# A change to a kernel

A Trainium2 kernel in Tile for eight cores. Each change is traced through the code before it is run; then its result is given, and at the end why.

## The reference

~~~python
import numpy as np
import jax
import jax.numpy as jnp
def _softmax(x, axis=-1):
    return jax.nn.softmax(x, axis=axis)
def _gelu(x):
    return jax.nn.gelu(x, approximate=True)
def _silu(x):
    return jax.nn.silu(x)
def _sigmoid(x):
    return jax.nn.sigmoid(x)
def _layernorm(x, axis=-1, eps=1e-5):
    m = jnp.mean(x, axis=axis, keepdims=True)
    v = jnp.var(x, axis=axis, keepdims=True)
    return (x - m) / jnp.sqrt(v + eps)
def _scatter_add(tgt, idx, src, axis=0):
    return tgt.at[idx].add(src)
def _segment_sum(src, seg, n):
    return jax.ops.segment_sum(src, seg, n)
kernel_name = 'mk_conv_preact_d1_conv_nchw64_8447ec'
def setup_float32(seed: int = 0):
    np.random.seed(seed)
    _w = jnp.asarray
    def _rec_inputs():
        import jax
        import jax.numpy as jnp
        _gk = jax.random.key(0)
        x = -0.0009438 + 1 * jax.random.normal(jax.random.fold_in(_gk, 1), (2, 64, 96, 96), jnp.float32)
        return x
    x = _rec_inputs()
    def _L0_conv_setup():
        import jax, jax.numpy as jnp
        import numpy as np
        C = 64
        def conv1x1(x, w, b):
            return jnp.einsum('bchw,oc->bohw', x, w) + b[None, :, None, None]
        key = jax.random.key(0)
        ks = jax.random.split(key, 7)
        B, H, W = (2, 96, 96)
        s = 1.0 / np.sqrt(C)
        return {'frame': jax.random.normal(ks[0], (B, C, H, W), dtype=jnp.float32), 'theta_w': jax.random.uniform(ks[1], (C, C), jnp.float32, -s, s), 'theta_b': jax.random.uniform(ks[2], (C,), jnp.float32, -s, s), 'phi_w': jax.random.uniform(ks[3], (C, C), jnp.float32, -s, s), 'phi_b': jax.random.uniform(ks[4], (C,), jnp.float32, -s, s), 'W_w': jax.random.uniform(ks[5], (C, C), jnp.float32, -s, s), 'W_b': jax.random.uniform(ks[6], (C,), jnp.float32, -s, s)}
    _L0_conv_all = _L0_conv_setup()
    _L0_conv_in = {k: v for k, v in _L0_conv_all.items() if k in ('theta_w', 'theta_b', 'phi_w', 'phi_b', 'W_w', 'W_b', )}
    del _L0_conv_all
    return {
        "x": x,
        "L0_conv_theta_w": _L0_conv_in["theta_w"],
        "L0_conv_theta_b": _L0_conv_in["theta_b"],
        "L0_conv_phi_w": _L0_conv_in["phi_w"],
        "L0_conv_phi_b": _L0_conv_in["phi_b"],
        "L0_conv_W_w": _L0_conv_in["W_w"],
        "L0_conv_W_b": _L0_conv_in["W_b"],
    }
def reference_float32(x, L0_conv_theta_w, L0_conv_theta_b, L0_conv_phi_w, L0_conv_phi_b, L0_conv_W_w, L0_conv_W_b):
    import jax
    import jax.numpy as jnp
    def _L0_conv_ref(frame, theta_w, theta_b, phi_w, phi_b, W_w, W_b):
        import jax, jax.numpy as jnp
        import numpy as np
        C = 64
        def conv1x1(x, w, b):
            return jnp.einsum('bchw,oc->bohw', x, w) + b[None, :, None, None]
        B, Cc, H, Wd = frame.shape
        N = H * Wd
        x = conv1x1(frame, theta_w, theta_b).reshape(B, Cc, N).transpose(0, 2, 1)
        y = conv1x1(frame, phi_w, phi_b).reshape(B, Cc, N)
        scores = jnp.einsum('bnc,bcm->bnm', x, y)
        attn = jax.nn.softmax(scores, axis=1)
        z = jnp.einsum('bnm,bnc->bmc', attn.transpose(0, 2, 1).transpose(0, 2, 1), x)
        z = jnp.einsum('bnm,bmc->bnc', attn, x)
        z = z.transpose(0, 2, 1).reshape(B, Cc, H, Wd)
        return conv1x1(z, W_w, W_b)
    def _gn(v, G=32, eps=1e-5):
        B_, C_, H_, W_ = v.shape
        g = v.reshape(B_, G, C_ // G, H_, W_)
        m = jnp.mean(g, axis=(2, 3, 4), keepdims=True)
        s = jnp.var(g, axis=(2, 3, 4), keepdims=True)
        return ((g - m) / jnp.sqrt(s + eps)).reshape(v.shape)
    def _ln_c(v, eps=1e-6):
        m = jnp.mean(v, axis=1, keepdims=True)
        s = jnp.var(v, axis=1, keepdims=True)
        return (v - m) / jnp.sqrt(s + eps)
    def _ln_t(v, eps=1e-5):
        m = jnp.mean(v, axis=-1, keepdims=True)
        s = jnp.var(v, axis=-1, keepdims=True)
        return (v - m) / jnp.sqrt(s + eps)
    def _to_tokens(v):
        B_, C_, H_, W_ = v.shape
        return v.reshape(B_, C_, H_ * W_).transpose(0, 2, 1)
    def _from_tokens(t, like):
        B_, C_, H_, W_ = like.shape
        return t.transpose(0, 2, 1).reshape(B_, C_, H_, W_)
    x = x + _L0_conv_ref(_gn(x), L0_conv_theta_w, L0_conv_theta_b, L0_conv_phi_w, L0_conv_phi_b, L0_conv_W_w, L0_conv_W_b)
    return x
_drawn_inputs = setup_float32
def setup_float32(seed=0):
    import zlib
    import numpy as np
    out = dict(_drawn_inputs(seed))
    spreads = {}
    factors = {}
    for name, (base, spread) in spreads.items():
        noise = np.random.default_rng([zlib.crc32(name.encode()), seed]).standard_normal(out[name].shape)
        drawn = base * np.exp(spread * noise) if base else spread * noise
        out[name] = jnp.asarray(drawn.astype(out[name].dtype))
    for name, factor in factors.items():
        out[name] = (out[name] * factor).astype(out[name].dtype)
    return out
def setup_inputs():
    return {k: jnp.asarray(v).astype(jnp.bfloat16) for k, v in setup_float32(0).items()}
def reference(**inputs):
    out = reference_float32(**{k: v.astype(jnp.float32) for k, v in inputs.items()})
    return jax.tree.map(lambda v: v.astype(jnp.bfloat16), out)
~~~

## The kernel

This version passes the check below.

~~~python
from concourse import bass, mybir
FP32 = mybir.dt.float32
BF16 = mybir.dt.bfloat16
I32 = mybir.dt.int32
ACT = mybir.ActivationFunctionType
ALU = mybir.AluOpType
AX = mybir.AxisListType
PE = mybir.EngineType.PE
ACTE = mybir.EngineType.Activation
DVE = mybir.EngineType.DVE
POOL = mybir.EngineType.Pool
NB = 2
C = 64
N = 9216
HN = N // 2
NQ = N // 8
HQ = NQ // 2
ST = 8
NST = N // (128 * ST)
EPS = 1e-5
VLAG = 5
FLAG = 6
ALAG = 10
NE = 8
PIECES = [[(0, 0, 512, 0, 0, 0), (0, 512, 512, 1, 0, 1), (0, 1024, 128, 2, 0, 0), (1, 0, 128, 2, 128, 0)],
          [(1, 128, 512, 0, 0, 1), (1, 640, 512, 1, 0, 0)]]
SPAN = [(0, 1280), (1280, 2304)]
PIECES3 = [[(0, 0, 512, 0, 0, 0), (0, 512, 512, 1, 0, 1), (0, 1024, 128, 2, 0, 0)],
           [(1, 0, 512, 0, 0, 1), (1, 512, 512, 1, 0, 0)],
           [(1, 1024, 128, 0, 0, 0)]]
SPAN3 = [(0, 1152), (1152, 2176), (2176, 2304)]
def input_shard_spec():
    return {}
def kernel(tc, ins, outs):
    nc = tc.nc
    x = ins["x"]
    tw, tb = ins["L0_conv_theta_w"], ins["L0_conv_theta_b"]
    pw, pb = ins["L0_conv_phi_w"], ins["L0_conv_phi_b"]
    ww, wb = ins["L0_conv_W_w"], ins["L0_conv_W_b"]
    out = outs[0]
    xf = x.rearrange("b c h w -> b c (h w)")
    of = out.rearrange("b c h w -> b c (h w)")
    groups8 = [list(range(8))]
    with tc.sbuf_pool(name="const", bufs=1) as cp, \
         tc.sbuf_pool(name="small", bufs=3) as sp, \
         tc.sbuf_pool(name="ebuf", bufs=1) as ep, \
         tc.psum_pool(name="ps", bufs=1) as pp:
        def ctile(shape, dt, name):
            return cp.tile(shape, dt, name=name)
        xq = [ctile([128, HQ], BF16, f"xq{b}") for b in range(NB)]
        xd = [ctile([128, NQ], BF16, f"xd{b}") for b in range(NB)]
        xr = [ctile([128, HN], BF16, f"xr{b}") for b in range(NB)]
        wts = ctile([C, 3, C], BF16, "wts")
        bia = ctile([C, 2], BF16, "bia")
        wbb = ctile([128, 1], BF16, "wbb")
        pid = nc.sync.partition_id()
        no = nc.sync.snap(pid * NQ)
        no2 = nc.sync.snap(pid * NQ + HQ)
        def load_q(b):
            nc.sync.dma_start(out=xq[b][0:C, :], in_=xf[b, :, bass.ds(no, HQ)])
            nc.sync.dma_start(out=xq[b][C:128, :], in_=xf[b, :, bass.ds(no2, HQ)])
        def load_d(b):
            for h in range(2):
                nc.sync.dma_start(out=xd[b][h * C:(h + 1) * C, :], in_=xf[b, :, bass.ds(no, NQ)])
        def load_r(b, lo, hi):
            for h in range(2):
                nc.scalar.dma_start(out=xr[b][h * C:(h + 1) * C, lo:hi], in_=xf[b, :, h * HN + lo: h * HN + hi])
        load_q(0)
        load_r(0, 0, 512)
        load_d(0)
        nc.gpsimd.dma_start(out=wts[:, 0, :], in_=tw[:, :])
        nc.gpsimd.dma_start(out=wts[:, 1, :], in_=pw[:, :])
        nc.gpsimd.dma_start(out=bia[:, 1:2], in_=pb[:].rearrange("(c o) -> c o", o=1))
        nc.gpsimd.dma_start(out=wts[:, 2, :], in_=ww[:, :])
        nc.gpsimd.dma_start(out=bia[:, 0:1], in_=tb[:].rearrange("(c o) -> c o", o=1))
        for h in range(2):
            nc.gpsimd.dma_start(out=wbb[h * C:(h + 1) * C, :], in_=wb[:].rearrange("(c o) -> c o", o=1))
        ri = ctile([128, 128], I32, "ri")
        ci = ctile([128, 128], I32, "ci")
        rj = ctile([128, 128], I32, "rj")
        cj = ctile([128, 128], I32, "cj")
        eq = ctile([128, 128], FP32, "eq")
        gmat = ctile([128, 128], FP32, "gmat")
        cmat = ctile([128, 128], FP32, "cmat")
        bmask = ctile([128, 128], FP32, "bmask")
        idd = ctile([C, 2, C], BF16, "idd")
        half = ctile([128, 1], FP32, "half")
        tbb = ctile([128, 128], BF16, "tbb")
        wT8 = ctile([128, 8, C], BF16, "wT8")
        SB = [pp.tile([128, 3, 512], FP32, name="SA"), pp.tile([128, 2, 512], FP32, name="SB")]
        Z0 = pp.tile([128, 512], FP32, name="Z0")
        Z1t = pp.tile([128, HQ - 512], FP32, name="Z1")
        U = pp.tile([128, 512], FP32, name="U")
        V = U
        Z1 = Z1t[:]
        d_ = [dict() for _ in range(NB)]
        def stats_local(b):
            st = ctile([128, 2, 6], FP32, f"st{b}")
            for k in range(2):
                nc.vector.bn_stats(out=st[:, k, :], in_=xq[b][:, k * (HQ // 2):(k + 1) * (HQ // 2)])
            al = ctile([128, 8, 12], FP32, f"stall{b}")
            with tc.collective(replica_groups=groups8, shared_outs=[al[:]], sems=1) as cc:
                inc = cc.remote_dma_broadcast_einops(al[:], st[:].rearrange("p a b -> p (a b)"),
                                                     remote_sem=cc.sems[0], repeat="R p f -> S p R f")
                cc.wait_inc(cc.sems[0], inc, acquire=[al[:]])
            d_[b]["stall"] = al
        def stats_a(b):
            d = d_[b]
            mv = ctile([128, 2], FP32, f"mv{b}")
            nc.vector.bn_aggr(out=mv[:], in_=d["stall"][:].rearrange("p a b -> p (a b)"))
            nc.vector.scalar_tensor_tensor(out=mv[:, 1:2], in0=mv[:, 0:1], scalar=mv[:, 0:1],
                                           in1=mv[:, 1:2], op0=ALU.mult, op1=ALU.add)
            d["mv"] = mv
        def stats_b(b):
            nc.tensor.matmul(V[:, 0:2], lhsT=gmat[:], rhs=d_[b]["mv"][:], start=True, stop=True)
            nc.tensor.matmul(V[:, 2:3], lhsT=cmat[:], rhs=d_[b]["mv"][:, 0:1], start=True, stop=True)
        def stats_c(b):
            gs = ctile([128, 3], FP32, f"gs{b}")
            nc.vector.tensor_copy(out=gs[:], in_=V[:, 0:3])
            var = ctile([128, 1], FP32, f"var{b}")
            nc.vector.tensor_mul(var[:], gs[:, 0:1], gs[:, 0:1])
            nc.vector.tensor_sub(var[:], gs[:, 1:2], var[:])
            nc.vector.tensor_scalar(out=var[:], in0=var[:], scalar1=0.0, scalar2=EPS, op0=ALU.max, op1=ALU.add)
            rstd = ctile([128, 1], FP32, f"rstd{b}")
            nc.gpsimd.tensor_tensor(out=rstd[:], in0=var[:], in1=half[:], op=ALU.pow)
            d_[b].update(gs=gs, rstd=rstd, xc=ctile([128, NQ], BF16, f"xc{b}"))
        def center_m(b, lo, hi, eng):
            sl = xr[b][:, lo:hi]
            eng.tensor_scalar(out=sl, in0=sl, scalar1=d_[b]["gs"][:, 0:1], scalar2=None, op0=ALU.subtract)
        def center_n(b, lo, hi, eng):
            eng.tensor_scalar(out=d_[b]["xc"][:, lo:hi], in0=xd[b][:, lo:hi], scalar1=d_[b]["gs"][:, 2:3],
                              scalar2=None, op0=ALU.subtract)
        def scale_u(b):
            al = ctile([128, 2, 128], BF16, f"al{b}")
            nc.vector.tensor_scalar(out=al[:], in0=mt0[:], scalar1=d_[b]["rstd"][:], scalar2=None, op0=ALU.mult)
            d_[b].update(al=al, u=ctile([128, 2, HN], BF16, f"u{b}"))
        def scale_v(b):
            pr = ctile([128, 128], BF16, f"pr{b}")
            nc.vector.tensor_scalar(out=pr[:], in0=pt0[:], scalar1=d_[b]["rstd"][:], scalar2=None, op0=ALU.mult)
            d_[b]["pr"] = pr
        def u_both(b, lo, hi):
            d = d_[b]
            w = hi - lo
            for k in range(2):
                nc.tensor.matmul(U[:, k * w:(k + 1) * w], lhsT=d["al"][:, k, :], rhs=xr[b][:, lo:hi],
                                 start=True, stop=True)
            nc.vector.tensor_scalar(out=d["u"][:, :, lo:hi], in0=U[:, 0:2 * w].rearrange("p (k w) -> p k w", k=2),
                                    scalar1=cst[:], scalar2=d["rstd"][:], op0=ALU.add, op1=ALU.mult)
        def u_stage(b, s):
            d = d_[b]
            sl = slice(s * 512, (s + 1) * 512)
            nc.tensor.matmul(U[:], lhsT=d["al"][:, 0, :], rhs=xr[b][:, sl], start=True, stop=True)
            nc.vector.tensor_scalar(out=d["u"][:, 0, sl], in0=U[:], scalar1=cst[:], scalar2=d["rstd"][:],
                                    op0=ALU.add, op1=ALU.mult)
            for h in range(2):
                nc.sync.dma_start(out=d["u"][(1 - h) * C:(2 - h) * C, 1, sl], in_=d["u"][h * C:(h + 1) * C, 0, sl])
        def v_stage(b, s):
            nc.tensor.matmul(V[:], lhsT=tbb[:], rhs=wT8[:].rearrange("p a b -> p (a b)"), start=True, stop=False)
            for j in range(4):
                lo = s * 512 + j * 128
                nc.tensor.matmul(V[:, j * 128:(j + 1) * 128], lhsT=xr[b][:, lo:lo + 128], rhs=d_[b]["pr"][:],
                                 start=False, stop=(j == 3))
        free = list(range(NE))
        ebuf = {}
        extra = ctile([128, 4], FP32, "extra")
        sums = {}
        land = {}
        vts = {}
        def scores(b, s, t, acc):
            d = d_[b]
            pair = t // 2
            if t % 4 == 0:
                jb = free.pop(0)
                ebuf[b, s, t // 4] = (jb, ep.tile([128, 4, NQ], BF16, name=f"e{jb}"))
            if t == 0:
                sums[b, s] = sp.tile([128, ST], FP32, name="sums")
            e = ebuf[b, s, t // 4][1]
            ef = e[:].rearrange("p a b -> p (a b)")
            off = (pair % 2) * 2 * NQ
            col = (s * 4 + pair) * 128
            steps = [t % 2] if not acc else ([0] if t % 2 == 0 else [1, 2])
            for k in steps:
                sb = SB[k % 2]
                lo, hi = (SPAN3 if acc else SPAN)[k]
                for h, c0, w, bank, bc, r in (PIECES3 if acc else PIECES)[k]:
                    nc.tensor.matmul(sb[:, bank, bc:bc + w],
                                     lhsT=d["u"][r * C:(r + 1) * C, int(r != h), col:col + 128],
                                     rhs=d["xc"][r * C:(r + 1) * C, c0:c0 + w], start=True, stop=True)
                kw = {}
                if acc:
                    dst = sums[b, s][:, t:t + 1] if k < 2 else extra[:, pair:pair + 1]
                    kw = dict(accum_out=dst)
                nc.scalar.activation(out=ef[:, off + lo:off + hi],
                                     in_=sb[:].rearrange("p a b -> p (a b)")[:, 0:hi - lo], func=ACT.Exp, **kw)
            if acc and t % 2 == 1:
                nc.vector.tensor_add(sums[b, s][:, t:t + 1], sums[b, s][:, t:t + 1], extra[:, pair:pair + 1])
        def tree(b, s, q, levels, prev=None):
            prev = ebuf[b, s, q][1][:] if prev is None else prev
            for lv in levels:
                w = NQ >> (lv + 1)
                nxt = sp.tile([128, 4, w], BF16, name=f"tree{lv}", bufs=1)
                nc.vector.tensor_tensor(out=nxt[:], in0=prev[:, :, 0:w], in1=prev[:, :, w:2 * w], op=ALU.add)
                prev = nxt[:]
            if levels[-1] == 3:
                nc.vector.reduce_sum(out=sums[b, s][:, q * 4:q * 4 + 4], in_=prev, axis=AX.X)
            return prev
        def gather_sums(b, s):
            L = ctile([128, 8, ST], FP32, f"land{b}_{s}")
            with tc.collective(replica_groups=groups8, shared_outs=[L[:]], sems=1) as cc:
                inc = cc.remote_dma_broadcast_einops(L[:], sums[b, s][:], remote_sem=cc.sems[0],
                                                     repeat="R p f -> S p R f")
                cc.wait_inc(cc.sems[0], inc, acquire=[L[:]])
            land[b, s] = L
        def normalise(b, s):
            tot = sp.tile([128, ST], FP32, name="tot")
            nc.vector.reduce_sum(out=tot[:], in_=land[b, s][:].rearrange("p r t -> p t r"), axis=AX.X)
            rec = sp.tile([128, ST], FP32, name="rec")
            nc.vector.reciprocal(out=rec[:], in_=tot[:])
            vt = sp.tile([128, ST, C], BF16, name="vt")
            nc.vector.tensor_tensor(out=vt[:], in0=V[:].rearrange("p (t c) -> p t c", t=ST),
                                    in1=rec[:].unsqueeze(2).to_broadcast([128, ST, C]), op=ALU.mult)
            vts[b, s] = vt
        def av(b, s, t):
            first, last = (s == 0 and t == 0), (s == NST - 1 and t == ST - 1)
            jb, e = ebuf[b, s, t // 4]
            for zt, lo, hi in ((Z0[:], 0, 512), (Z1, 512, HQ)):
                for h in range(2):
                    nc.tensor.matmul(zt[h * C:(h + 1) * C, :], lhsT=vts[b, s][:, t, :],
                                     rhs=e[:, t % 4, h * HQ + lo:h * HQ + hi], start=first, stop=last)
            if t % 4 == 3:
                free.append(jb)
        mine = [ctile([128, HQ], BF16, f"mine{b}") for b in range(NB)]
        every = [ctile([128, 8, HQ], BF16, f"every{b}") for b in range(NB)]
        def evac(b):
            for zt, lo, hi in ((Z0[:], 0, 512), (Z1, 512, HQ)):
                nc.vector.scalar_tensor_tensor(out=mine[b][:, lo:hi], in0=zt, scalar=wbd[:], in1=xq[b][:, lo:hi],
                                               op0=ALU.add, op1=ALU.add)
        def deliver(b):
            with tc.collective(replica_groups=groups8, shared_outs=[every[b][:]], sems=1) as cc:
                inc = cc.remote_dma_broadcast_einops(every[b][:], mine[b][:], remote_sem=cc.sems[0],
                                                     repeat="R P F -> S P R F")
                cc.wait_inc(cc.sems[0], inc, acquire=[every[b][:]])
            for h in range(2):
                nc.sync.dma_start(
                    out=of[b].rearrange("c (r f) -> c r f", r=8)[:, :, h * HQ:(h + 1) * HQ],
                    in_=every[b][h * C:(h + 1) * C, :, :])
        with tc.manual_schedule(engines={PE, ACTE, DVE, POOL}):
            nc.gpsimd.iota(ri[:], [[0, 128]], base=0, channel_multiplier=1)
            nc.gpsimd.iota(ci[:], [[1, 128]], base=0, channel_multiplier=0)
            nc.scalar.preload_act_table(ACT.Exp)
            stats_local(0)
            nc.vector.memset(half[:], -0.5)
            nc.vector.tensor_scalar(out=rj[:], in0=ri[:], scalar1=63, scalar2=None, op0=ALU.bitwise_and)
            nc.vector.tensor_scalar(out=cj[:], in0=ci[:], scalar1=63, scalar2=None, op0=ALU.bitwise_and)
            nc.vector.tensor_tensor(out=eq[:], in0=rj[:], in1=cj[:], op=ALU.is_equal)
            nc.vector.tensor_scalar(out=cmat[:], in0=eq[:], scalar1=0.5, scalar2=None, op0=ALU.mult)
            nc.vector.tensor_scalar(out=rj[:], in0=rj[:], scalar1=1, scalar2=None, op0=ALU.logical_shift_right)
            nc.vector.tensor_scalar(out=cj[:], in0=cj[:], scalar1=1, scalar2=None, op0=ALU.logical_shift_right)
            nc.vector.tensor_tensor(out=eq[:], in0=rj[:], in1=cj[:], op=ALU.is_equal)
            nc.vector.tensor_scalar(out=gmat[:], in0=eq[:], scalar1=0.25, scalar2=None, op0=ALU.mult)
            nc.vector.tensor_tensor(out=idd[:, 0, :], in0=ri[0:C, 0:C], in1=ci[0:C, 0:C], op=ALU.is_equal)
            nc.vector.tensor_copy(out=idd[:, 1, :], in_=idd[:, 0, :])
            nc.vector.tensor_scalar(out=rj[:], in0=ri[:], scalar1=64, scalar2=None, op0=ALU.bitwise_and)
            nc.vector.tensor_scalar(out=cj[:], in0=ci[:], scalar1=64, scalar2=None, op0=ALU.bitwise_and)
            nc.vector.tensor_tensor(out=bmask[:], in0=rj[:], in1=cj[:], op=ALU.is_equal)
            nc.vector.memset(tbb[:], 0.0)
            nc.vector.memset(wT8[:], 0.0)
            mt0 = ctile([128, 2, 128], FP32, "mt0")
            pt0 = ctile([128, 128], FP32, "pt0")
            wtd = ctile([C, 2, 2, C], BF16, "wtd")
            cst = ctile([128, 1], FP32, "cst")
            wbd = ctile([128, 1], FP32, "wbd")
            nc.vector.tensor_copy(out=wtd[:, 0], in_=wts[:, 0, :].unsqueeze(1).to_broadcast([C, 2, C]))
            nc.vector.tensor_copy(out=wtd[:, 1], in_=wts[:, 1, :].unsqueeze(1).to_broadcast([C, 2, C]))
            thd = wtd[:, 0].rearrange("p a b -> p (a b)")
            phd = wtd[:, 1].rearrange("p a b -> p (a b)")
            nc.tensor.matmul(U[:, 0:128], lhsT=phd, rhs=thd, start=True, stop=True)
            nc.vector.tensor_tensor(out=mt0[:, 0, :], in0=U[:, 0:128], in1=bmask[:], op=ALU.mult)
            nc.vector.tensor_tensor(out=mt0[:, 1, :], in0=U[:, 0:128], in1=mt0[:, 0, :], op=ALU.subtract)
            nc.tensor.matmul(V[:, 0:1], lhsT=thd, rhs=bia[:, 1:2], start=True, stop=True)
            nc.vector.tensor_copy(out=cst[:], in_=V[:, 0:1])
            stats_a(0)
            stats_b(0)
            stats_c(0)
            center_m(0, 0, 512, nc.vector)
            center_n(0, 0, NQ, nc.vector)
            scale_u(0)
            u_both(0, 0, 128)
            load_r(0, 512, 2560)
            load_r(0, 2560, HN)
            load_q(1)
            load_d(1)
            def setup(slot):
                if slot == 0:
                    u_both(0, 128, 320)
                    u_both(0, 320, 512)
                    center_m(0, 512, 2560, nc.vector)
                    center_m(0, 2560, HN, nc.vector)
                elif slot == 1:
                    u_stage(0, 1)
                elif slot == 2:
                    nc.tensor.matmul(U[0:C, 0:128], lhsT=wts[:, 2, :], rhs=idd[:].rearrange("p a b -> p (a b)"),
                                     start=True, stop=True)
                    nc.vector.tensor_copy(
                        out=wT8[0:C].rearrange("p (a b) c -> p a (b c)", a=4),
                        in_=U[0:C, 0:128].unsqueeze(1).to_broadcast([C, 4, 128]))
                    nc.vector.tensor_copy(out=tbb[0:C, :], in_=bia[:, 0:1].to_broadcast([C, 128]))
                elif slot == 3:
                    nc.tensor.matmul(U[:, 0:128], lhsT=thd, rhs=wT8[0:C, 0:2, :].rearrange("p a b -> p (a b)"),
                                     start=True, stop=True)
                    nc.vector.tensor_tensor(out=pt0[:], in0=U[:, 0:128], in1=bmask[:], op=ALU.mult)
                    scale_v(0)
                    nc.vector.tensor_copy(out=wbd[:], in_=wbb[:])
                elif slot == 14:
                    stats_local(1)
                    load_r(1, 0, HN)
                elif slot == 20:
                    stats_a(1)
                elif slot == 23:
                    stats_b(1)
                elif slot == 24:
                    stats_c(1)
                elif slot == 30:
                    center_n(1, 0, HQ, nc.gpsimd)
                    center_n(1, HQ, NQ, nc.gpsimd)
                    scale_u(1)
                elif slot == 39:
                    scale_v(1)
                elif slot in (28, 29, 36, 37, 38, 44, 45, 46, 47):
                    k = (28, 29, 36, 37, 38, 44, 45, 46, 47).index(slot)
                    center_m(1, k * 512, (k + 1) * 512, nc.gpsimd)
            todo = []
            slot = 0
            def at(when, fn):
                todo.append((when, fn))
            def run():
                todo.sort(key=lambda e: e[0])
                due = [f for w, f in todo if w <= slot]
                todo[:] = [(w, f) for w, f in todo if w > slot]
                for f in due:
                    f()
            for b in range(NB):
                for s in range(NST):
                    lastst = b == NB - 1 and s == NST - 1
                    for t in range(ST):
                        acc = lastst and t >= 4
                        scores(b, s, t, acc)
                        setup(slot)
                        run()
                        if t == 1 and not (b == 0 and s == 0):
                            nb, ns = (b, s + 1) if s + 1 < NST else (b + 1, 0)
                            if nb < NB:
                                u_stage(nb, ns)
                        slot += 1
                        if t % 4 == 3 and not acc:
                            head = tree(b, s, t // 4, [0])
                            at(slot, lambda b=b, s=s, q=t // 4, p=head: tree(b, s, q, [1, 2, 3], p))
                    base = slot
                    at(base, lambda b=b, s=s: gather_sums(b, s))
                    at(base + VLAG, lambda b=b, s=s: v_stage(b, s))
                    at(base + FLAG, lambda b=b, s=s: normalise(b, s))
                    for t in range(ST):
                        at(base + ALAG + (t // 2) * 2, lambda b=b, s=s, t=t: av(b, s, t))
                    if s == NST - 1:
                        at(base + ALAG + ST - 2, lambda b=b: evac(b))
                        at(base + ALAG + ST - 1, lambda b=b: deliver(b))
            while todo:
                run()
                slot += 1
~~~

## The check

Each version is built for the chip and then run in the instruction-level simulator with its race detector on. The run must end, and the outputs must be finite and agree with the reference within bounds. A version can fail by a data race, a semaphore race, a deadlock, NaN or inf, wrong values, a read of memory that it has not written, or a refusal by the build. The simulator fills memory that was never written with NaN and refuses most reads of bytes that still belong to an earlier tile. Tile gives a tile its slot at its first write; tiles of one tag take their slots in the order in which the code first writes them, while other ready work may be reordered; a deadlock over slots is found when the kernel is built.

## Change 1, to the kernel above

~~~diff
--- before.py
+++ after.py
@@ -316,18 +316,18 @@
                     load_r(1, 0, HN)
                 elif slot == 20:
                     stats_a(1)
-                elif slot == 23:
+                elif slot == 27:
                     stats_b(1)
-                elif slot == 24:
+                elif slot == 28:
                     stats_c(1)
-                elif slot == 30:
+                elif slot == 31:
                     center_n(1, 0, HQ, nc.gpsimd)
                     center_n(1, HQ, NQ, nc.gpsimd)
                     scale_u(1)
                 elif slot == 39:
                     scale_v(1)
-                elif slot in (28, 29, 36, 37, 38, 44, 45, 46, 47):
-                    k = (28, 29, 36, 37, 38, 44, 45, 46, 47).index(slot)
+                elif slot in (36, 37, 38, 44, 45, 46, 47, 52, 53):
+                    k = (36, 37, 38, 44, 45, 46, 47, 52, 53).index(slot)
                     center_m(1, k * 512, (k + 1) * 512, nc.gpsimd)
             todo = []
             slot = 0
@@ -360,9 +360,9 @@
                     at(base + VLAG, lambda b=b, s=s: v_stage(b, s))
                     at(base + FLAG, lambda b=b, s=s: normalise(b, s))
                     for t in range(ST):
-                        at(base + ALAG + (t // 2) * 2, lambda b=b, s=s, t=t: av(b, s, t))
+                        at(base + ALAG + (t // (3 if s == NST - 1 else 2)) * 2, lambda b=b, s=s, t=t: av(b, s, t))
                     if s == NST - 1:
-                        at(base + ALAG + ST - 2, lambda b=b: evac(b))
+                        at(base + ALAG + ST - 3, lambda b=b: evac(b))
                         at(base + ALAG + ST - 1, lambda b=b: deliver(b))
             while todo:
                 run()
~~~

### Trace

1. The diff, hunk by hunk.
- `stats_b(1)` moves from slot 23 to 27. It writes V, the same tile as U, columns 0 to 2, on PE.
- `stats_c(1)` moves from 24 to 28. It reads V and creates `gs1`, `var1`, `rstd1` and `xc1`.
- `center_n(1, ...)` and `scale_u(1)` move from 30 to 31. They touch `xd[1]`, `xc1`, `al1` and `u1`.
- The nine `center_m(1, ...)` slots become 36, 37, 38, 44, 45, 46, 47, 52, 53. They touch `xr[1]` in place on Pool.
- `av` for `s == NST - 1` is placed at `base + 10 + (t // 3) * 2`. It touches Z0, Z1, `ebuf`, `vts` and `free`.
- `evac` moves from `base + 16` to `base + 15`. It reads Z0 and Z1 and writes `mine[b]`. `deliver` stays at `base + 17`.

2. Slot numbers. NST = 9216 / 1024 = 9 and ST = 8, so batch 0 takes slots 0 to 71 and batch 1 takes 72 to 143. Inside a slot the order is `scores`, `setup(slot)`, `run()`, then `u_stage` when `t == 1`. For stage s of batch 0, `base` = 8(s+1); for batch 1 it is 72 + 8(s+1).

3. Does `stats_b(1)` at slot 27 destroy live contents of the shared bank? `V = U`, so every user counts. `u_stage` issues at 9, 17, 25, 33. `v_stage` runs at base + 5, that is 21, 29, 37, and `normalise` at 22, 30, 38. The nearest earlier pair is the `u_stage` at 25, whose matmul and DVE `tensor_scalar` are both issued there. Then `stats_b` at 27, `stats_c` copying `V[:, 0:3]` at 28, and `v_stage` in `run()` at 29. No matmul into U lies between 27 and the copy at 28. The next write is `nc.tensor.matmul(V[:], lhsT=tbb[:], ..., start=True, stop=False)`, after the copy in program order; Tile orders that WAR. The pair 29/30 is not split by any setup slot.

4. Do the two `start=True` matmuls in `stats_b` harm each other? They write columns 0:2 and 2:3. The Trainium skill's PSUM page says such a start clears written-bits over the whole bank but not data. Neither group accumulates later, so the copy sees all three columns. `v_stage` starts with a full-width `start=True` matmul, so its four accumulating matmuls find set bits on all 512 columns.

5. Is every `d_[1]` entry made before its new first use? `d_[b]["mv"]` is made at 20 by `stats_a(1)`, before 27. `gs`, `rstd`, `xc` come from `d_[b].update(gs=gs, rstd=rstd, xc=...)` at 28. The old tuple had `center_m` at 28 and 29; both are gone, and the first is now at 36. `center_n` at 31 reads `gs[:, 2:3]`, three slots after it is written. `scale_u` at 31 reads `rstd` and `mt0`; `scale_v` at 39 reads `rstd` and `pt0`, the latter from slot 3.

6. Does the `elif` chain swallow any slot? The branch slots are 0 to 3, 14, 20, 27, 28, 31, 39 and the tuple. The tuple holds none of the others, so no branch is hidden. The tuple has nine entries, so k runs 0 to 8 and `(k + 1) * 512` reaches 4608 = HN. First trip: slot 36, k = 0, columns 0:512. Middle: slot 45, k = 4, columns 2048:2560. Last: slot 53, k = 8, columns 4096:4608. Each column is centred once.

7. Is centring finished before a reader? `xr[1]` is read first by `u_stage(1, 0)`, issued at b = 0, s = 8, t = 1, slot 65. `v_stage(1, 0)` is at 85. Both follow 53 in program order, so Tile sees the writer before the reader. The load `load_r(1, 0, HN)` at 14 precedes 36. `xc1` is read by `scores` from slot 72, and written at 31. `al1` and `u1` are used at 65.

8. Pool operands: `center_m` and `center_n` still take SBUF `xr`, `xd`, `xc` and `gs`; no PSUM operand reaches Pool. V is copied to `gs` by VectorE before that.

9. The new `av` placement for s = 8. The expression `(3 if s == NST - 1 else 2)` is evaluated at once, outside the lambda. t = 0, 1, 2 go to +10; t = 3, 4, 5 to +12; t = 6, 7 to +14. In batch 0, base = 72, so the slots are 82, 84, 86. The s = 7 `av` calls end at 64 + 16 = 80, before 82, so the accumulation order holds, and `last` still falls on the final call. Batch 1's first `av`, the one with `start=True`, is at 80 + 10 = 90.

10. Are the inputs ready at the earlier slots? `normalise(0, 8)` is at 78 and `vts[b, s] = vt` is set there, before 82. The `e` halves were written by slot 71. For batch 1, base = 144: `normalise` at 150, `av` at 154, 156, 158, in the trailing `while todo` loop. The `vt` tag has three slots; stage s is last read by +14 or +16, while its slot would be rewritten three stages later, at +30.

11. Does the `free` list change? t = 3 still frees at +12; t = 7 frees at +14 instead of +16. The order of appends is unchanged, so the first-in first-out sequence of `e` tags is the same cycle. First trip: allocations at 0, 4, 8, 12, 16, 20 happen before the first append in `run()` at 20, so six of eight are taken. The change only frees sooner. The `e` tile's release depends on reads that precede any re-use by at least two allocations.

12. Does `evac` at +15 run too early? That was the question raised by shifting it back by one. All eight `av` calls of the stage are at +14 or before, so slot 87 in batch 0 follows 86. It needs Z0 and Z1 complete, and the `stop=last` matmul was issued at 86. The next write into Z is at 90. In batch 1, 159 follows 158. Had `av` kept the old spacing, t = 6 and 7 at +16 would have come after it; the `// 3` removes that.

13. DVE order near `evac`: at slot 86 `normalise(1, 0)` waits on a gather started at 80; no wait on `evac` exists there. `evac` waits only on PE work issued before it, so no cycle forms. PE at 88 and later does not wait on `evac` until Z is restarted at 90. `deliver` at 89 reads `mine[0]`, written at 87. The order of collectives is unchanged: `gather_sums(1, 1)` at 88, `deliver(0)` at 89, each with its own `cc.sems[0]`.

14. Weighing. No new buffer, shape or semaphore appears, and space is unchanged. The riskiest new access is `evac` reading Z0 and Z1 one slot earlier; the line `base + ALAG + (t // (3 if s == NST - 1 else 2)) * 2` closes it, with its last call at +14. The second is V at 27 and 28, closed by the first `v_stage` after it at 29. No fault was met, so the forecast is a pass.

Verdict before the run: it passes the check (chance of passing: 94 in 100).

### Result

The version passed the check.

## Why change 1 passed

A near version produced NaN or inf:

~~~text
concourse.bass_interp.WorkerFailure: Worker process crashed during simulation: 1 (exit code 1), 2 (exit code 1), 3 (exit code 1), 4 (exit code 1), 5 (exit code 1), 6 (exit code 1), 7 (exit code 1), 8 (exit code 1)
Worker 1 raised bass_rust.NonfiniteError: dt.float32@SA_142_set:[[1536, 128], [1, 1280]]_acted has 85225 nonfinite elements, 52.0172119140625%
(The other workers' errors are in this exception's `raised`, and on stderr.)
~~~

From that version to this one:

~~~diff
--- before.py
+++ after.py
@@ -317,9 +317,9 @@
                 elif slot == 20:
                     stats_a(1)
-                elif slot == 25:
+                elif slot == 27:
                     stats_b(1)
-                elif slot == 26:
+                elif slot == 28:
                     stats_c(1)
-                elif slot == 30:
+                elif slot == 31:
                     center_n(1, 0, HQ, nc.gpsimd)
                     center_n(1, HQ, NQ, nc.gpsimd)
@@ -327,6 +327,6 @@
                 elif slot == 39:
                     scale_v(1)
-                elif slot in (28, 29, 36, 37, 38, 44, 45, 46, 47):
-                    k = (28, 29, 36, 37, 38, 44, 45, 46, 47).index(slot)
+                elif slot in (36, 37, 38, 44, 45, 46, 47, 52, 53):
+                    k = (36, 37, 38, 44, 45, 46, 47, 52, 53).index(slot)
                     center_m(1, k * 512, (k + 1) * 512, nc.gpsimd)
             todo = []
@@ -361,7 +361,7 @@
                     at(base + FLAG, lambda b=b, s=s: normalise(b, s))
                     for t in range(ST):
-                        at(base + ALAG + (t // 2) * 2, lambda b=b, s=s, t=t: av(b, s, t))
+                        at(base + ALAG + (t // (3 if s == NST - 1 else 2)) * 2, lambda b=b, s=s, t=t: av(b, s, t))
                     if s == NST - 1:
-                        at(base + ALAG + ST - 2, lambda b=b: evac(b))
+                        at(base + ALAG + ST - 3, lambda b=b: evac(b))
                         at(base + ALAG + ST - 1, lambda b=b: deliver(b))
             while todo:
~~~

The fragile place is the one PSUM tile with two names, `V = U`. `stats_b(1)` leaves the batch 1 group and channel statistics in `V[:, 0:3]`, and they must survive until `stats_c(1)` copies them to `gs1`. Within a slot the order is `scores`, `setup(slot)`, `run()`, then `u_stage` when `t == 1`.

The near version has `elif slot == 25:` for `stats_b(1)`. Slot 25 is s = 3, t = 1, so `u_stage(0, 4)` follows in the same slot and its `nc.tensor.matmul(U[:], ...)` overwrites all 512 columns. `stats_c(1)` at 26 then copies three columns of batch 0's u product. The two PE writes keep their queue order and Tile orders the DVE reads against them, so nothing races; the values are simply another stage's.

The variance is clamped at 0 and EPS added, so a negative difference gives an rstd near 316. `al` and `u` each carry a factor rstd, so a score can carry its square, about 100000, and the unshifted `ACT.Exp` overflows: the message reports 85225 of 128 × 1280 elements of an SA tile non-finite. It does not name the statistics, but the two diffs together show that the near version differs from the passing kernel at the top only in these two slots, 25 and 26 in place of 23 and 24, so the overwrite is what made the values non-finite.

Here `elif slot == 27:` and `elif slot == 28:` place both calls after slot 25's `u_stage` and before slot 29's `v_stage`, with no writer of U between. The deciding rule, the slot order, comes from the code.

The trace in hindsight. The forecast was right. Step 3 decided it: it lists the `u_stage` matmul at 25, `stats_b` at 27, the copy at 28 and `v_stage` at 29, and finds no other write to U between 27 and 28. The near version's run, where the pair straddles that `u_stage`, supports this reading. Step 14 ranks `evac` above V; `evac` is indeed closed by the last `av` at +14. No step rests on a left-out line. The pass settles the doubts of steps 10 to 13 for the simulator only; no run on a chip is shown.

To carry over. When a producer and its later copy share a PSUM tile with other stages and are moved to new slots, list every writer of that tile under all its names, with the order inside the slot, and check that none falls between the two.
